# A change to a kernel

A Trainium2 kernel in Tile. Each change is traced through the code before it is run; then its result is given, and at the end why.

## The kernel

This version passes the check below.

~~~python
from collections import deque, namedtuple
from contextlib import ExitStack
import concourse.bass as bass
import concourse.tile as tile
from concourse import mybir
from concourse.bass import ts
from concourse.masks import make_identity
from concourse._compat import with_exitstack
FP = mybir.dt.float32
BF = mybir.dt.bfloat16
I32 = mybir.dt.int32
AF = mybir.ActivationFunctionType
ALU = mybir.AluOpType
AX = mybir.AxisListType
PSUM = bass.MemoryType.PSUM
P = 128
QB = 512
SUPPRESS = 20.0
EPS = 1e-5
Piece = namedtuple("Piece", "run cost")
def spans(total, step):
    return [(a, min(step, total - a)) for a in range(0, total, step)]
@with_exitstack
def tile_cross_attention_stack(ctx: ExitStack, tc: tile.TileContext, t: dict, out: bass.AP):
    nc = tc.nc
    x, cond = t["x"], t["ctx_2048"]
    _, S, C = x.shape
    _, T, CT = cond.shape
    NQ = S // P
    NC = C // P
    NCT = CT // P
    NB = S // QB
    QT = QB // P
    TCH = spans(T, P)
    NT = len(TCH)
    TBK = spans(T, 512)
    NK = len(TBK)
    TAIL, NTAIL = TBK[-1]
    masked_names = ["L0_xattn_", "L2_xattn_", "L3_xattn_"]
    NP = 17
    const = ctx.enter_context(tc.tile_pool(name="const", bufs=1))
    weights = ctx.enter_context(tc.tile_pool(name="weights", bufs=2))
    heads = ctx.enter_context(tc.tile_pool(name="heads", bufs=2))
    probs = ctx.enter_context(tc.tile_pool(name="probs", bufs=NP))
    work = ctx.enter_context(tc.tile_pool(name="work", bufs=2))
    small = ctx.enter_context(tc.tile_pool(name="small", bufs=2))
    dram = ctx.enter_context(tc.tile_pool(name="dram", bufs=1, space=bass.MemoryType.DRAM))
    ps_s = ctx.enter_context(tc.tile_pool(name="ps_s", bufs=2, space=PSUM))
    ps_b = ctx.enter_context(tc.tile_pool(name="ps_b", bufs=1, space=PSUM))
    ps_o = ctx.enter_context(tc.tile_pool(name="ps_o", bufs=1, space=PSUM))
    ps_m = ctx.enter_context(tc.tile_pool(name="ps_m", bufs=1, space=PSUM))
    ident = const.tile([P, P], FP, name="ident")
    make_identity(nc, ident)
    ones = const.tile([P, P], FP, name="ones")
    nc.vector.memset(ones, 1.0)
    xs = const.tile([P, NB, NC, QB], FP, name="xs")
    x_rows = [probs.tile([P, QT, C], FP, name="p") for _ in range(NB)]
    for b in range(NB):
        nc.scalar.dma_start(
            out=x_rows[b], in_=x[0, ts(b, QB), :].rearrange("(n p) c -> p n c", p=P)
        )
    xT_dram = [dram.tile([NB, P, NC, QB], FP, name=f"xT{l}") for l in range(4)]
    ctxT_dram = dram.tile([P, NCT, T], FP, name="ctxT")
    NL = len(masked_names)
    NTOK = 4 * NL
    def token_numbers():
        idx = const.tile([P, NTOK], I32, name="tok_idx")
        for l, name in enumerate(masked_names):
            for s, which in ((0, "A"), (2, "B")):
                nc.sync.dma_start(
                    out=idx[:, 4 * l + s : 4 * l + s + 2],
                    in_=t[name + "token_indices_" + which]
                    .rearrange("(o s) -> o s", o=1).to_broadcast((P, 2)),
                )
        tok = const.tile([P, NTOK], FP, name="tok")
        nc.vector.tensor_copy(tok, idx)
        wrap = small.tile([P, NTOK], FP, name="wrap", bufs=1)
        nc.vector.tensor_scalar(wrap, tok, 0.0, float(T), ALU.is_lt, ALU.mult)
        nc.vector.tensor_tensor(tok, tok, wrap, ALU.add)
        return tok
    def key_order(tok):
        N = NT + NTAIL
        pos = probs.tile([P, N], FP, name="p")
        nc.gpsimd.iota(
            pos[:, :NT], pattern=[[P, NT]], base=0, channel_multiplier=1,
            allow_small_or_imprecise_dtypes=True,
        )
        nc.gpsimd.iota(
            pos[:, NT:], pattern=[[1, NTAIL]], base=TAIL, channel_multiplier=0,
            allow_small_or_imprecise_dtypes=True,
        )
        square = [P, NTOK, NTOK]
        def across(v):
            return v.rearrange("p (j o) -> p j o", o=1).to_broadcast(square)
        def along(v):
            return v.rearrange("p (o i) -> p o i", o=1).to_broadcast(square)
        before = probs.tile(square, FP, name="p")
        nc.gpsimd.memset(before, 1.0)
        nc.gpsimd.affine_select(
            before, before, pattern=[[1, NTOK], [-1, NTOK]], compare_op=ALU.is_gt, fill=0.0,
            base=0, channel_multiplier=0,
        )
        pair = probs.tile(square, FP, name="p")
        first = const.tile([P, NTOK], FP, name="first")
        keep = small.tile([P, NTOK], FP, name="keep", bufs=1)
        nc.vector.tensor_tensor(pair, across(tok), along(tok), ALU.is_equal)
        nc.vector.tensor_tensor(pair, pair, before, ALU.mult)
        nc.vector.tensor_reduce(first, pair, AX.X, ALU.max)
        nc.vector.tensor_scalar(first, first, 0.0, None, ALU.is_equal)
        nc.vector.scalar_tensor_tensor(first, tok, 0.0, first, ALU.is_ge, ALU.mult)
        nc.vector.scalar_tensor_tensor(first, tok, float(T), first, ALU.is_lt, ALU.mult)
        rank = const.tile([P, NTOK], FP, name="rank")
        nc.vector.tensor_tensor(pair, along(tok), across(tok), ALU.is_lt)
        nc.vector.tensor_tensor(pair, pair, along(first), ALU.mult)
        nc.vector.tensor_reduce(rank, pair, AX.X, ALU.add)
        count = small.tile([P, 1], FP, name="count", bufs=1)
        nc.vector.tensor_reduce(count, first, AX.X, ALU.add)
        where = small.tile([P, NTOK], FP, name="where", bufs=1)
        nc.vector.tensor_tensor(where, tok, rank, ALU.subtract)
        nc.vector.tensor_tensor(where, where, first, ALU.mult)
        nc.vector.tensor_scalar(keep, first, -4.0 * T, 4.0 * T, ALU.mult, ALU.add)
        nc.vector.tensor_tensor(where, where, keep, ALU.add)
        mine = small.tile([P, NTOK], FP, name="mine", bufs=1)
        nc.vector.tensor_tensor(mine, tok, first, ALU.mult)
        wide = [P, N, NTOK]
        def tokens_of(v):
            return v.rearrange("p (o j) -> p o j", o=1).to_broadcast(wide)
        def at_positions(v):
            return v.rearrange("p (n o) -> p n o", o=1).to_broadcast(wide)
        test = probs.tile(wide, FP, name="p")
        src = const.tile([P, N], FP, name="src")
        spec = probs.tile([P, N], FP, name="p")
        place = probs.tile([P, N], FP, name="p")
        nc.vector.tensor_tensor(test, at_positions(pos), tokens_of(where), ALU.is_ge)
        nc.vector.tensor_reduce(src, test, AX.X, ALU.add)
        nc.vector.tensor_tensor(src, src, pos, ALU.add)
        nc.vector.tensor_scalar(place, pos, count, float(T), ALU.add, ALU.subtract)
        nc.vector.scalar_tensor_tensor(src, place, 0.0, src, ALU.is_lt, ALU.mult)
        nc.vector.tensor_tensor(test, at_positions(place), tokens_of(rank), ALU.is_equal)
        nc.vector.tensor_tensor(test, test, tokens_of(mine), ALU.mult)
        nc.vector.tensor_reduce(spec, test, AX.X, ALU.add)
        nc.vector.tensor_tensor(src, src, spec, ALU.add)
        rows = const.tile([P, NT], I32, name="src_rows")
        nc.vector.tensor_copy(rows, src[:, :NT])
        return rows, src[:, NT:]
    def context_slice(c, held):
        a = TCH[c][0]
        n = sum(m for _, m in TCH[c : c + 2])
        ct = work.tile([P, NCT, 2 * P], FP, name="ct", bufs=3)
        nc.sync.dma_start(out=ct[:, :, :n], in_=ctxT_dram[:, :, a : a + n])
        for d in range(len(TCH[c : c + 2])):
            held[c + d] = lambda k, d=d: ct[:, k, d * P : (d + 1) * P]
    def first_context_slice(i):
        tiles = [probs.tile([P, 2, 512], FP, name="p") for _ in range(NCT // 2)]
        a0, n0 = TBK[i]
        for c in range(4 * i, min(4 * i + 4, NT)):
            a, n = TCH[c]
            rows = probs.tile([P, CT], FP, name="p")
            nc.gpsimd.indirect_dma_start(
                out=rows[:n, :], out_offset=None, in_=cond[0],
                in_offset=bass.IndirectOffsetOnAxis(ap=src_rows[:n, c : c + 1], axis=0),
            )
            pt = ps_s.tile([P, NCT, P], FP, name="s")
            for k in range(NCT):
                nc.tensor.transpose(pt[:, k, :n], rows[:n, ts(k, P)], ident[:n, :n])
            for k, ct in zip(range(0, NCT, 2), tiles):
                to = ct[:, :, a - a0 : a - a0 + n]
                if k:
                    nc.vector.tensor_copy(to, pt[:, k : k + 2, :n])
                else:
                    nc.scalar.copy(to, pt[:, k : k + 2, :n])
        for k, ct in zip(range(0, NCT, 2), tiles):
            nc.sync.dma_start(out=ctxT_dram[:, k : k + 2, a0 : a0 + n0], in_=ct[:, :, :n0])
        return lambda c, k: tiles[k // 2][:, k % 2, TCH[c][0] - a0 : TCH[c][0] - a0 + P]
    MX, RA, RB, RE = 0, 3, 6, 9
    HALVES = (0, 64)
    max_keys = const.tile([P, P], BF, name="max_keys")
    tail_keys = [const.tile([P, NTAIL], BF, name=f"tail_keys{l}") for l in range(NL)]
    max_cols = const.tile([P, QT, P], FP, name="max_cols")
    bias_rows = const.tile([P, S], BF, name="bias_rows")
    def three_parts(src, shape, put):
        rest = src
        for i in range(2):
            part = small.tile([P, *shape], BF, name=f"part{i}")
            nc.vector.tensor_copy(part, rest)
            nc.vector.tensor_copy(put(i), part)
            less = small.tile([P, *shape], FP, name=f"less{i}")
            nc.vector.tensor_tensor(less, rest, part, ALU.subtract)
            rest = less
        nc.vector.tensor_copy(put(2), rest)
    def token_rows():
        masks = probs.tile([P, 2, NQ], FP, name="p")
        with nc.allow_non_contiguous_dma(reason="2048 values of a mask, once"):
            nc.sync.dma_start(out=masks[:, 0, :], in_=t["mask_S_fk1"].rearrange("(n p) -> p n", p=P))
            nc.sync.dma_start(out=masks[:, 1, :], in_=t["mask_S_fk0"].rearrange("(n p) -> p n", p=P))
        nc.vector.tensor_scalar(masks, masks, -1.0, 1.0, ALU.mult, ALU.add)
        nc.vector.tensor_scalar(masks, masks, -SUPPRESS, None, ALU.mult)
        nc.gpsimd.memset(max_cols, 0.0)
        parts = probs.tile([P, 6, NQ], FP, name="p")
        for m in range(2):
            three_parts(masks[:, m, :], [NQ], lambda i: parts[:, 3 * m + i, :])
        row_of = small.tile([P, 3], FP, name="row_of", bufs=1)
        for j, (r0, r1) in enumerate(((MX, RA), (RA, RB), (RB, RE))):
            for h in HALVES:
                nc.vector.tensor_reduce(
                    row_of[h : h + 64, j : j + 1], ident[h : h + 64, h + r0 : h + r1], AX.X, ALU.add
                )
        for b in range(NB):
            for h in HALVES:
                nc.vector.tensor_copy(
                    max_cols[:, :, h + RA : h + RE],
                    parts[:, :, b * QT : (b + 1) * QT].rearrange("p r q -> p q r"),
                )
            pt = ps_m.tile([P, QT, P], FP, name="pm")
            for q in range(QT):
                nc.tensor.transpose(pt[:, q, :], max_cols[:, q, :], ident)
            nc.vector.tensor_copy(bias_rows[:, ts(b, QB)], pt.rearrange("p a b -> p (a b)"))
        nc.gpsimd.memset(max_cols, 0.0)
        nc.vector.memset(max_keys, 0.0)
        for h in HALVES:
            nc.vector.memset(max_keys[h : h + RA, :], 1.0)
        for l in range(NL):
            marks = probs.tile([P, 2, NTAIL], FP, name="p")
            for to, j in ((0, 0), (1, 2)):
                nc.vector.tensor_scalar(
                    marks[:, to, :], src_tail, tok[:, 4 * l + j : 4 * l + j + 1], None,
                    ALU.is_equal,
                )
                nc.vector.scalar_tensor_tensor(
                    marks[:, to, :], src_tail, tok[:, 4 * l + j + 1 : 4 * l + j + 2],
                    marks[:, to, :], ALU.is_equal, ALU.max,
                )
            only = probs.tile([P, NTAIL], FP, name="p")
            nc.vector.tensor_tensor(only, marks[:, 0, :], marks[:, 1, :], ALU.is_gt)
            nc.vector.tensor_scalar(tail_keys[l], only, row_of[:, 1:2], row_of[:, 0:1], ALU.mult, ALU.add)
            nc.vector.scalar_tensor_tensor(
                tail_keys[l], marks[:, 1, :], row_of[:, 2:3], tail_keys[l], ALU.mult, ALU.add
            )
    bo_of = []
    with nc.allow_non_contiguous_dma(reason="columns of 256 values"):
        for name in masked_names:
            bo_of.append(const.tile([P, NC], FP, name="bo_" + name))
            nc.gpsimd.dma_start(out=bo_of[-1], in_=t[name + "bo"].rearrange("(k p) -> p k", p=P))
    normw = const.tile([P, NC], FP, name="normw")
    with nc.allow_non_contiguous_dma(reason="one column of 256 values"):
        nc.gpsimd.dma_start(out=normw, in_=t["L1_xattn_norm_w"].rearrange("(k p) -> p k", p=P))
    den_rows = const.tile([P, 2], FP, name="den_rows")
    one_row = const.tile([P, 1], FP, name="one_row")
    nc.gpsimd.memset(one_row, 0.0)
    for h, r in enumerate(HALVES):
        nc.gpsimd.tensor_copy(den_rows[:, h : h + 1], ident[:, r + 16 : r + 17])
        nc.gpsimd.memset(one_row[r : r + RA, :], 1.0)
    class Block:
        pass
    class Masked:
        BLOCKS, HEADS = 8, 2
        SUBS = [(0, 1)]
        def __init__(self, l):
            self.l, self.name = l, masked_names[l]
        def load(self, n):
            u = Block()
            u.layer, u.n = self, n
            u.kT = u.v = None
            u.wq = weights.tile([P, NC, P], FP, name="wq")
            u.wk = weights.tile([P, NCT, P], FP, name="wk", bufs=1)
            u.wv = weights.tile([P, NCT, P], FP, name="wv", bufs=1)
            for to, w in ((u.wq, "Wq"), (u.wk, "Wk"), (u.wv, "Wv")):
                nc.sync.dma_start(
                    out=to,
                    in_=t[self.name + w][:, ts(n, P)].rearrange("(k p) f -> p k f", p=P),
                )
            return u
        def load_wo(self, u):
            u.wo = weights.tile([P, C], FP, name="wo")
            nc.sync.dma_start(out=u.wo, in_=t[self.name + "Wo"][ts(u.n, P), :])
        def wo(self, u, sub):
            return u.wo
        def projections(self, u):
            def keys(c, ct):
                if u.kT is None:
                    u.kT = heads.tile([P, T], FP, name="kT")
                a, m = TCH[c]
                pk = ps_m.tile([P, QB], FP, name="pm")[:, :m]
                for k in range(NCT):
                    nc.tensor.matmul(
                        pk, u.wk[:, k, :], ct(k)[:, :m], start=(k == 0), stop=(k == NCT - 1)
                    )
                nc.scalar.copy(u.kT[:, a : a + m], pk)
            def values(c, ct):
                if u.v is None:
                    u.v = heads.tile([P, NT, P], FP, name="v")
                m = TCH[c][1]
                pv = ps_m.tile([P, QB], FP, name="pm")[:m, :P]
                for k in range(NCT):
                    nc.tensor.matmul(
                        pv, ct(k)[:, :m], u.wv[:, k, :], start=(k == 0), stop=(k == NCT - 1)
                    )
                nc.scalar.copy(u.v[:m, c, :], pv)
            return keys, values
        def own_keys(self, u):
            return []
        def own_values(self, u):
            return []
        def query_pieces(self, unit):
            xt = unit.transposed_x()
            half = QB // 2
            def queries(j):
                if j == 0:
                    unit.q = heads.tile([P, QB], FP, name="q")
                part = ts(j, half)
                pq = ps_m.tile([P, QB], FP, name="pm")[:, :half]
                for k in range(NC):
                    nc.tensor.matmul(
                        pq, unit.u.wq[:, k, :], xt[:, k, part], start=(k == 0), stop=(k == NC - 1)
                    )
                nc.scalar.mul(unit.q[:, part], pq, 64 ** -0.5)
            return [(7 + j, Piece(lambda j=j: queries(j), 1.0)) for j in range(2)]
    class Grouped:
        BLOCKS, HEADS = 4, 2
        SUBS = [(0, 1), (2, 3)]
        name = "L1_xattn_"
        OWN = 32
        ka = vs = None
        Q_PARTS = (0, 0, 0, 1, 1, 1, 2, 2)
        K_PARTS = (0, 1, 2, 0, 1, 2, 0, 1)
        def stackers(self, kind, parts):
            both = [const.tile([P, 4, 8, 16], BF, name=f"{kind}{x}") for x in "ab"]
            for x in both:
                nc.gpsimd.memset(x, 0.0)
            for j, part in enumerate(parts):
                half = 0 if part == 0 else 64
                nc.gpsimd.tensor_copy(
                    both[part // 2][:, :, j, :],
                    ident[:, half : half + 64].rearrange("p (h d) -> p h d", d=16),
                )
            return both
        def load(self, n):
            u = Block()
            u.layer, u.n = self, n
            u.kT = u.v = None
            if n == 0:
                self.sel_q = self.stackers("sel_q", self.Q_PARTS)
                self.sel_k = self.stackers("sel_k", self.K_PARTS)
                self.last_q = const.tile([P, 2, P], BF, name="last_q")
                self.last_k = const.tile([P, 4, P], BF, name="last_k")
                nc.gpsimd.memset(self.last_q, 0.0)
                nc.gpsimd.memset(self.last_k, 0.0)
                for h, r in enumerate(HALVES):
                    to = slice(r + self.OWN, r + self.OWN + 16)
                    for i in range(2):
                        j = 64 + 16 * self.SUBS[i][h]
                        nc.gpsimd.tensor_copy(self.last_q[:, i, to], ident[:, j : j + 16])
                    for g in range(4):
                        j = 64 + 16 * g
                        nc.gpsimd.tensor_copy(self.last_k[:, g, to], ident[:, j : j + 16])
                self.wk = weights.tile([P, NCT, 2, 64], FP, name="wk", bufs=1)
                self.wv = weights.tile([P, NCT, 64], FP, name="wv", bufs=1)
                for half in range(2):
                    nc.sync.dma_start(
                        out=self.wk[:, :, half, :],
                        in_=t[self.name + "wk"].rearrange("(k p) f -> p k f", p=P),
                    )
                nc.sync.dma_start(
                    out=self.wv, in_=t[self.name + "wv"].rearrange("(k p) f -> p k f", p=P)
                )
            u.wq = weights.tile([P, NC, 2, 64], FP, name="wq")
            for half in range(2):
                nc.sync.dma_start(
                    out=u.wq[:, :, half, :],
                    in_=t[self.name + "wq"][:, ts(n, 64)].rearrange("(k p) f -> p k f", p=P),
                )
            return u
        def load_wo(self, u):
            u.wo_of = weights.tile([P, 2, C], FP, name="wo")
            nc.gpsimd.memset(u.wo_of, 0.0)
            for i in range(2):
                for h, r in enumerate(HALVES):
                    j = 64 * u.n + 16 * self.SUBS[i][h]
                    nc.sync.dma_start(
                        out=u.wo_of[r : r + 16, i, :], in_=t[self.name + "wo"][j : j + 16, :]
                    )
        def wo(self, u, sub):
            return u.wo_of[:, sub, :]
        def split(self, src, a, b, scale):
            top = slice(64, P)
            nc.scalar.mul(a, src, scale)
            rest = work.tile([P, 512], FP, name="rest", bufs=1)
            less = rest[top, : src.shape[1]]
            nc.vector.scalar_tensor_tensor(
                less, src[top], scale, a[top], ALU.mult, ALU.subtract
            )
            nc.vector.tensor_copy(a[top], less)
            nc.vector.tensor_tensor(b[top], less, a[top], ALU.subtract)
        def stack(self, dst, sel, j, a, b):
            n = a.shape[1]
            ps = ps_m.tile([P, 512], FP, name="pm")
            nc.tensor.matmul(
                ps[:, :n], sel[0][:, j].rearrange("p t d -> p (t d)"), a, start=True, stop=False
            )
            nc.tensor.matmul(
                ps[:, :n], sel[1][64:, j].rearrange("p t d -> p (t d)"), b[64:],
                start=False, stop=True,
            )
            nc.vector.tensor_copy(dst, ps[:, :n])
        def projections(self, u):
            if u.n:
                return None
            def keys(c, ct):
                if self.ka is None:
                    self.ka = heads.tile([P, T], BF, name="ka", bufs=1)
                    self.kb = heads.tile([P, T], BF, name="kb", bufs=1)
                a, m = TCH[c]
                pk = ps_m.tile([P, QB], FP, name="pm")[:, :m]
                for k in range(NCT):
                    nc.tensor.matmul(
                        pk, self.wk[:, k].rearrange("p h d -> p (h d)"), ct(k)[:, :m],
                        start=(k == 0), stop=(k == NCT - 1),
                    )
                self.split(pk, self.ka[:, a : a + m], self.kb[:, a : a + m], 1.0)
            def values(c, ct):
                if self.vs is None:
                    self.vs = heads.tile([P, NT, 64], FP, name="vs", bufs=1)
                m = TCH[c][1]
                pv = ps_m.tile([P, QB], FP, name="pm")[:m, :64]
                for k in range(NCT):
                    nc.tensor.matmul(
                        pv, ct(k)[:, :m], self.wv[:, k, :], start=(k == 0), stop=(k == NCT - 1)
                    )
                nc.scalar.copy(self.vs[:m, c, :], pv)
            return keys, values
        def own_keys(self, u):
            def begin():
                u.kT = heads.tile([P, T], FP, name="kT")
                both = u.kT[:, :].bitcast(BF)
                u.k8, u.k9 = both[:, :T], both[:, T:]
            def stacked(a, n):
                if u.kT is None:
                    begin()
                self.stack(
                    u.k8[:, a : a + n], self.sel_k, u.n, self.ka[:, a : a + n],
                    self.kb[:, a : a + n],
                )
            def last(a, n):
                ps = ps_m.tile([P, 512], FP, name="pm")
                nc.tensor.matmul(
                    ps[:, :n], self.last_k[64:, u.n, :], self.kb[64:, a : a + n],
                    start=True, stop=True,
                )
                nc.scalar.activation(
                    u.k9[:, a : a + n], ps[:, :n], AF.Identity, bias=one_row
                )
            found = []
            for a, n in TBK:
                found.append(Piece(lambda a=a, n=n: stacked(a, n), n / 1000))
                found.append(Piece(lambda a=a, n=n: last(a, n), n / 2000))
            return found
        def own_values(self, u):
            def spread():
                u.v = heads.tile([P, NT, P], FP, name="v")
                nc.gpsimd.memset(u.v, 0.0)
                for r in HALVES:
                    nc.gpsimd.memset(u.v[:, :, r + 16 : r + 17], 1.0)
                    for c0, n, m in ((0, NT - 1, P), (NT - 1, 1, TCH[-1][1])):
                        nc.gpsimd.tensor_copy(
                            u.v[:m, c0 : c0 + n, r : r + 16],
                            self.vs[:m, c0 : c0 + n, ts(u.n, 16)],
                        )
            return [Piece(spread, 0.0)]
        def query_pieces(self, unit):
            u = unit.u
            found = []
            half = QB // 2
            if unit.sub == 0:
                xt = unit.transposed_x()
                def queries(j):
                    if j == 0:
                        u.qab = heads.tile([P, 2, QB], BF, name="q")
                    part = ts(j, half)
                    pq = ps_m.tile([P, QB], FP, name="pm")[:, :half]
                    for k in range(NC):
                        nc.tensor.matmul(
                            pq, u.wq[:, k].rearrange("p h d -> p (h d)"), xt[:, k, part],
                            start=(k == 0), stop=(k == NC - 1),
                        )
                    self.split(pq, u.qab[:, 0, part], u.qab[:, 1, part], 16 ** -0.5)
                found = [(7 + j, Piece(lambda j=j: queries(j), 1.0)) for j in range(2)]
            def stacked(h):
                if h == 0:
                    unit.q8 = work.tile([P, 2, QB], BF, name="q8", bufs=3)
                self.stack(
                    unit.q8[:, h, :], self.sel_q, unit.pair[h], u.qab[:, 0, :], u.qab[:, 1, :]
                )
            def last():
                ps = ps_m.tile([P, QB], FP, name="pm")
                nc.tensor.matmul(
                    ps, self.last_q[64:, unit.sub, :], u.qab[64:, 1, :], start=True, stop=True
                )
                unit.max_rows = work.tile([P, QB], BF, name="max_rows", bufs=3)
                nc.scalar.copy(unit.max_rows, ps)
            return found + [
                (10, Piece(lambda: stacked(0), 0.5)), (11, Piece(lambda: stacked(1), 0.5)),
                (12, Piece(last, 0.25)),
            ]
    layers = [Masked(0), Grouped(), Masked(1), Masked(2)]
    def first_x(b):
        pt = ps_s.tile([P, NC, QB], FP, name="s")
        for k in range(NC):
            for q in range(QT):
                nc.tensor.transpose(pt[:, k, ts(q, P)], x_rows[b][:, q, ts(k, P)], ident)
        nc.scalar.copy(xs[:, b, 0, :], pt[:, 0, :])
        nc.vector.tensor_copy(xs[:, b, 1, :], pt[:, 1, :])
    def keep(l, b):
        nc.sync.dma_start(out=xT_dram[l][b], in_=xs[:, b])
    def normalize(l, b):
        held = {}
        def squares():
            held["x"] = work.tile([P, NC, QB], FP, name="xT")
            nc.scalar.activation(held["x"], xs[:, b], AF.Square)
        def rms():
            pt = ps_m.tile([P, QB], FP, name="pm")
            for k in range(NC):
                nc.tensor.matmul(
                    pt, ones, held["x"][:, k, :], start=(k == 0), stop=(k == NC - 1)
                )
            held["rms"] = work.tile([P, QB], FP, name="rest", bufs=1)
            nc.vector.tensor_scalar(held["rms"], pt, 1.0 / C, EPS, ALU.mult, ALU.add)
            nc.scalar.activation(held["rms"], held["rms"], AF.Sqrt)
        def divide(q):
            part = ts(q, P)
            by = held["rms"][:, part]
            nc.vector.reciprocal(by, by)
            for k in range(NC):
                nc.vector.scalar_tensor_tensor(
                    held["x"][:, k, part], xs[:, b, k, part], normw[:, k : k + 1], by,
                    ALU.mult, ALU.mult,
                )
            if q == QT - 1:
                nc.sync.dma_start(out=xT_dram[l][b], in_=held["x"])
        return [
            (10, Piece(squares, 0.0)), (11, Piece(rms, 2.0)),
            *((12 + q, Piece(lambda q=q: divide(q), 0.0)) for q in range(QT)),
        ]
    def rows_out(b):
        pt = ps_s.tile([P, QT, C], FP, name="s")
        for q in range(QT):
            for k in range(NC):
                nc.tensor.transpose(pt[:, q, ts(k, P)], xs[:, b, k, ts(q, P)], ident)
        rows = work.tile([P, QT, C], FP, name="ct", bufs=3)
        half = QT // 2
        nc.scalar.copy(rows[:, :half, :], pt[:, :half, :])
        nc.vector.tensor_copy(rows[:, half:, :], pt[:, half:, :])
        for q0 in (0, half):
            nc.sync.dma_start(
                out=out[0, b * QB + q0 * P : b * QB + (q0 + half) * P, :].rearrange(
                    "(n p) c -> p n c", p=P
                ),
                in_=rows[:, q0 : q0 + half, :],
            )
    def on_all_partitions(cols, to):
        rows = dram.tile([2, P, QT], FP, name="cols", bufs=4)
        with nc.allow_non_contiguous_dma(reason="1024 values, four at a time"):
            nc.sync.dma_start(out=rows.rearrange("h p q -> p h q"), in_=cols)
        for tile_, heads_ in to:
            src = rows[heads_].rearrange("(o h) p q -> o (h p q)", o=1)
            nc.sync.dma_start(out=tile_, in_=src.to_broadcast(tile_.shape))
    class Unit:
        def __init__(self, l, u, b, sub):
            self.l, self.u, self.b, self.sub = l, u, b, sub
            self.layer = u.layer
            self.pair = self.layer.SUBS[sub]
            self.masked = isinstance(self.layer, Masked)
            self.p = [None] * NT
        @staticmethod
        def rows(h):
            return slice(64 * h, 64 * h + 64)
        def transposed_x(self):
            if self.masked and self.u.n == 0:
                return xs[:, self.b]
            xt = work.tile([P, NC, QB], FP, name="xT")
            nc.sync.dma_start(out=xt, in_=xT_dram[self.l][self.b])
            return xt
        def scores(self, c, spare):
            if self.masked:
                self.masked_scores(c)
            else:
                self.grouped_scores(c, spare)
        def masked_scores(self, c):
            a, m = TCH[c]
            s = ps_s.tile([P, 2, QB], FP, name="s")
            for h in range(2):
                r = self.rows(h)
                nc.tensor.matmul(
                    s[:m, h, :], self.u.kT[r, a : a + m], self.q[r, :],
                    start=True, stop=(a != TAIL),
                )
            if a == TAIL:
                for h in range(2):
                    r = self.rows(h)
                    nc.tensor.matmul(
                        s[:m, h, :], tail_keys[self.layer.l][r, :], bias_rows[r, ts(self.b, QB)],
                        start=False, stop=True,
                    )
            p = self.p[c] = probs.tile([P, 2, QB], FP, name="p")
            nc.scalar.copy(p[:m], s[:m])
            if c == 1:
                self.top = work.tile([P, 2, QB], FP, name="top", bufs=1)
                nc.vector.tensor_tensor(self.top, s, self.p[0], ALU.max)
            elif c:
                nc.vector.tensor_tensor(self.top[:m], s[:m], self.top[:m], ALU.max)
        def grouped_scores(self, i, spare):
            if i == 0:
                self.top = small.tile([P, 2, QT, NK], FP, name="row_top")
            s = spare()
            full = QT * (NK - 1)
            if i < full:
                q, k = divmod(i, NK - 1)
                todo = [(q, *TBK[k], 0)]
            else:
                todo = [(q, TAIL, NTAIL, q * NTAIL) for q in range(QT)]
            for q, a, n, at in todo:
                for h in range(2):
                    nc.tensor.matmul(
                        s[:, h, at : at + n], self.q8[:, h, ts(q, P)], self.u.k8[:, a : a + n],
                        start=True, stop=True,
                    )
            if i < full:
                nc.vector.tensor_reduce(self.top[:, :, q, k : k + 1], s, AX.X, ALU.max)
            else:
                nc.vector.tensor_reduce(
                    self.top[:, :, :, NK - 1],
                    s[:, :, : QT * NTAIL].rearrange("p h (q k) -> p h q k", k=NTAIL),
                    AX.X, ALU.max,
                )
        def maxima(self):
            ntop = self.ntop = small.tile([P, 2, QT], FP, name="ntop")
            if self.masked:
                pt = ps_s.tile([P, 2, QT, P], FP, name="s")
                for h in range(2):
                    for q in range(QT):
                        nc.tensor.transpose(pt[:, h, q, :], self.top[:, h, ts(q, P)], ident)
                nc.vector.tensor_reduce(ntop, pt, AX.X, ALU.max, negate=True)
            else:
                nc.vector.tensor_reduce(ntop, self.top, AX.X, ALU.max, negate=True)
                by_half = max_cols.rearrange("p q (h c) -> p h q c", h=2)
                three_parts(ntop, [2, QT], lambda i: by_half[:, :, :, MX + i])
        def maxima_spread(self):
            if self.masked:
                self.less = ps_b.tile([P, 2, QB], FP, name="b")
                for h in range(2):
                    for q in range(QT):
                        nc.tensor.transpose(
                            self.less[:, h, ts(q, P)],
                            self.ntop[:, h, q : q + 1].to_broadcast((P, P)), ident,
                        )
                return
            pt = ps_s.tile([P, QT, P], FP, name="s")
            for q in range(QT):
                nc.tensor.transpose(pt[:, q, :], max_cols[:, q, :], ident)
            rows = pt.rearrange("p a b -> p (a b)")
            for r in HALVES:
                nc.vector.tensor_copy(self.max_rows[r : r + RA, :], rows[r : r + RA, :])
        def subtract(self, c):
            if self.masked:
                m = TCH[c][1]
                nc.vector.tensor_tensor(self.p[c][:m], self.p[c][:m], self.less[:m], ALU.add)
        def exp(self, c, spare):
            u = self.u
            a, m = TCH[c]
            if self.masked:
                p = self.p[c]
                nc.scalar.activation(p[:m], p[:m], AF.Exp)
                if c == 0:
                    self.sums = work.tile([P, 2, QB], FP, name="sums")
                    nc.gpsimd.tensor_copy(self.sums, p)
                else:
                    nc.gpsimd.tensor_tensor(self.sums[:m], self.sums[:m], p[:m], ALU.add)
                return
            s = spare()
            for h in range(2):
                nc.tensor.matmul(
                    s[:m, h, :], u.k8[:, a : a + m], self.q8[:, h, :], start=True, stop=False
                )
            for h in range(2):
                r = self.rows(h)
                nc.tensor.matmul(
                    s[:m, h, :], u.k9[r, a : a + m], self.max_rows[r, :], start=False, stop=True
                )
            p = self.p[c] = probs.tile([P, 2, QB], FP, name="p")
            nc.scalar.activation(p[:m], s[:m], AF.Exp)
        def values(self, c):
            u = self.u
            _, m = TCH[c]
            if c == 0:
                self.po = ps_o.tile([P, QB], FP, name="po")
            for h in range(2):
                r = self.rows(h)
                nc.tensor.matmul(
                    self.po[r, :], u.v[:m, c, r], self.p[c][:m, h, :],
                    start=(c == 0), stop=(c == NT - 1),
                )
            if c == NT - 1:
                self.oT = work.tile([P, QB], FP, name="oT", bufs=1)
                nc.scalar.copy(self.oT, self.po)
        @property
        def last(self):
            return self.sub == len(self.layer.SUBS) - 1
        def denominators(self, h):
            if h == 0:
                self.rden = small.tile([P, 2, QT], FP, name="rden")
            rden = self.rden
            if self.masked:
                pt = ps_m.tile([P, QT, P], FP, name="pm")
                for q in range(QT):
                    nc.tensor.transpose(pt[:, q, :], self.sums[:, h, ts(q, P)], ident)
                nc.vector.tensor_reduce(rden[:, h, :], pt, AX.X, ALU.add)
                if h == 0:
                    return
                nc.vector.reciprocal(rden, rden)
            else:
                pd = ps_m.tile([P, QT, 2], FP, name="pm")
                for q in range(QT):
                    nc.tensor.matmul(
                        pd[:, q, :], self.oT[:, ts(q, P)], den_rows, start=True, stop=True
                    )
                nc.vector.reciprocal(rden, pd.rearrange("p q h -> p h q"))
            by = work.tile([P, P, QT], FP, name="by", bufs=1)
            on_all_partitions(
                rden,
                [(by[self.rows(h)].rearrange("r p q -> r (p q)"), slice(h, h + 1)) for h in range(2)],
            )
            self.by = by.rearrange("r p q -> r q p")
        def divide(self):
            oT = self.oT.rearrange("r (q p) -> r q p", p=P)
            nc.gpsimd.tensor_tensor(oT, oT, self.by, ALU.mult)
        def project(self, k):
            py = ps_m.tile([P, QB], FP, name="pm")
            wo = self.layer.wo(self.u, self.sub)
            nc.tensor.matmul(py, wo[:, ts(k, P)], self.oT, start=True, stop=True)
            to = xs[:, self.b, k, :]
            if self.masked and self.u.n == self.layer.BLOCKS - 1:
                bo = bo_of[self.layer.l][:, k : k + 1]
                nc.vector.scalar_tensor_tensor(to, py, bo, to, ALU.add, ALU.add)
            else:
                nc.vector.tensor_tensor(to, py, to, ALU.add)
        def finish(self):
            found = [(1 + h, Piece(lambda h=h: self.denominators(h), 0.5)) for h in range(2)]
            if not self.masked:
                found = [(1, Piece(lambda: self.denominators(0), 1.0))]
            found.append((6, Piece(self.divide, 0.0)))
            return found + [(8 + k, Piece(lambda k=k: self.project(k), 1.0)) for k in range(NC)]
    blocks = [(l, n) for l, layer in enumerate(layers) for n in range(layer.BLOCKS)]
    tok = token_numbers()
    made = {(0, 0): layers[0].load(0)}
    src_rows, src_tail = key_order(tok)
    units = []
    for i, (l, n) in enumerate(blocks):
        for b in range(NB):
            for sub in range(len(layers[l].SUBS)):
                units.append((i, b, sub))
    of = {}
    def unit_of(k):
        if k not in of:
            i, b, sub = units[k]
            of[k] = Unit(blocks[i][0], made[blocks[i]], b, sub)
        return of[k]
    for b in range(NB):
        first_x(b)
        keep(0, b)
        if b == 0:
            for _, piece in layers[0].query_pieces(unit_of(0)):
                piece.run()
    keys, values = layers[0].projections(made[0, 0])
    for i in range(NK):
        ct = first_context_slice(i)
        for c in range(4 * i, min(4 * i + 4, NT)):
            keys(c, lambda k: ct(c, k))
            values(c, lambda k: ct(c, k))
    layers[0].load_wo(made[0, 0])
    class Pieces:
        def __init__(self):
            self.fill, self.later = deque(), deque()
            self.due = {}
            self.credit = 0.0
        def at(self, step, found):
            for steps, piece in found:
                self.due.setdefault(step + steps, []).append(piece)
        def step(self, step, share, cost):
            self.credit = max(min(self.credit + share - cost, 1.5), -1.5)
            for piece in self.due.pop(step, ()):
                piece.run()
                self.credit -= piece.cost
            while self.fill and self.credit >= self.fill[0].cost / 2:
                piece = self.fill.popleft()
                piece.run()
                self.credit -= piece.cost
        def release(self):
            self.fill.extend(self.later)
            self.later.clear()
        def flush(self):
            self.release()
            while self.fill:
                self.fill.popleft().run()
        def left(self):
            return sum(piece.cost for queue in (self.fill, self.later) for piece in queue)
    pieces = Pieces()
    def start_block(i):
        if i + 1 == len(blocks):
            return
        l, n = blocks[i + 1]
        layer = layers[l]
        nxt = made[l, n] = layer.load(n)
        loads, held = deque(), {}
        def chunks(make, cost):
            def piece(c):
                make(c, held[c])
                if (c % 2 or c == NT - 1) and loads:
                    loads.popleft()()
            loads.extend(lambda c=c: context_slice(c, held) for c in range(0, NT, 2))
            return [Piece(lambda c=c: piece(c), cost(TCH[c][1])) for c in range(NT)]
        makers = layer.projections(nxt)
        first, second = [], []
        if makers:
            first = chunks(makers[0], lambda m: m / P)
            second = chunks(makers[1], lambda m: 1.0)
            for _ in range(3):
                loads.popleft()()
        first += layer.own_keys(nxt)
        second += layer.own_values(nxt)
        grouped = i and not isinstance(layers[blocks[i - 1][0]], Masked)
        (pieces.later if grouped else pieces.fill).extend(first)
        pieces.later.extend(second)
    def after(k):
        i, b, _ = units[k]
        l, n = blocks[i]
        if n + 1 < layers[l].BLOCKS or not of[k].last:
            return []
        if l + 1 == len(layers):
            return [(10, Piece(lambda: rows_out(b), 1.0))]
        if isinstance(layers[l + 1], Masked):
            return [(10, Piece(lambda: keep(l + 1, b), 0.0))]
        return normalize(l + 1, b)
    DELAY, LAG = 2, 1
    N = len(units) * NT
    turn = 0
    for step in range(N + NT + DELAY + LAG + 16):
        ka, ca = divmod(step, NT)
        kb, cb = divmod(step - NT - DELAY, NT)
        kv, cv = divmod(step - NT - DELAY - LAG, NT)
        scoring = unit_of(ka) if ka < len(units) else None
        exping = of[kb] if 0 <= kb < len(units) else None
        valuing = of[kv] if 0 <= kv < len(units) else None
        if scoring:
            i, b, sub = units[ka]
            place = b * len(scoring.layer.SUBS) + sub
            if place == ca == 0:
                pieces.flush()
                start_block(i)
            if place == 2 and ca == 0 and i + 1 < len(blocks):
                layers[blocks[i + 1][0]].load_wo(made[blocks[i + 1]])
        top = of[ka - 1] if 0 < ka <= len(units) and ca < 2 else None
        three = not (scoring and scoring.masked) and not (exping and exping.masked)
        def spare():
            nonlocal turn
            turn += 1
            if three and turn % 3 == 0:
                return ps_b.tile([P, 2, QB], FP, name="b")
            return ps_s.tile([P, 2, QB], FP, name="s")
        if step == 3:
            token_rows()
        if exping:
            exping.subtract(cb)
        if scoring:
            scoring.scores(ca, spare)
        if exping:
            exping.exp(cb, spare)
        if top and ca == 0:
            top.maxima()
        if valuing:
            valuing.values(cv)
        if top and ca == 1:
            top.maxima_spread()
        if scoring and ca == 5 and ka + 1 < len(units):
            ahead = unit_of(ka + 1)
            pieces.at(step - ca, ahead.layer.query_pieces(ahead))
        if valuing and cv == NT - 1:
            pieces.at(step, valuing.finish() + after(kv))
            if units[kv + 1 : kv + 2] and units[kv + 1][0] != units[kv][0]:
                pieces.release()
        share = 0.0
        if scoring:
            units_left = NB * len(scoring.layer.SUBS) - place - ca / NT
            own = 7.0 if scoring.masked else 4.6
            share = (pieces.left() + own * units_left) / (NT * units_left)
        pieces.step(step, share, 1.0 if top and top.masked else 0.0)
    last = {}
    order = mybir.DependencyInfo(mybir.DependencyClass.NoSync, mybir.DependencyReason.DATA)
    for ins in nc.cur_bb.bb.instructions:
        if ins.engine in (nc.tensor.engine, nc.scalar.engine, nc.vector.engine):
            if ins.engine in last:
                tc.add_manual_dep(ins, last[ins.engine].name, order, reason="written order")
            last[ins.engine] = ins
_PARTS = {
    "L0_xattn_": ["Wq", "Wk", "Wv", "Wo", "bo", "token_indices_A", "token_indices_B"],
    "L1_xattn_": ["wq", "wk", "wv", "wo", "norm_w"],
    "L2_xattn_": ["Wq", "Wk", "Wv", "Wo", "bo", "token_indices_A", "token_indices_B"],
    "L3_xattn_": ["Wq", "Wk", "Wv", "Wo", "bo", "token_indices_A", "token_indices_B"],
}
_INS = ["x", "ctx_2048", "mask_S_fk1", "mask_S_fk0"] + [p + n for p, ns in _PARTS.items() for n in ns]
def kernel(**inputs):
    import numpy as _np
    import concourse.bacc as _bacc
    import concourse.tile as _tile
    from concourse import mybir as _mybir
    from concourse.bass_utils import run_bass_kernel_spmd as _run
    nc = _bacc.Bacc("TRN2", target_bir_lowering=False, num_devices=1)
    arrays, aps = {}, {}
    for name in _INS:
        a = _np.ascontiguousarray(inputs[name])
        arrays[f"in_{name}_dram"] = a
        aps[name] = nc.dram_tensor(
            f"in_{name}_dram", a.shape, _mybir.dt.from_np(a.dtype), kind="ExternalInput"
        ).ap()
    shape = arrays["in_x_dram"].shape
    out = nc.dram_tensor("out_0_dram", shape, _mybir.dt.float32, kind="ExternalOutput").ap()
    with _tile.TileContext(nc) as tc:
        tile_cross_attention_stack(tc, aps, out)
    r = _run(nc, [arrays], core_ids=[0])
    return r.results[0]["out_0_dram"]
~~~

## The check

Each version is built for the chip and then run in the instruction-level simulator with its race detector on. The run must end, and the outputs must be finite and agree with the reference within bounds. A version can fail by a data race, a semaphore race, a deadlock, NaN or inf, wrong values, a read of memory that it has not written, or a refusal by the build. The simulator fills memory that was never written with NaN and refuses most reads of bytes that still belong to an earlier tile. Tile gives a tile its slot at its first write; tiles of one tag take their slots in the order in which the code first writes them, while other ready work may be reordered; a deadlock over slots is found when the kernel is built.

## Change 1, to the kernel above

~~~diff
--- before.py
+++ after.py
@@ -37,7 +37,7 @@
     NK = len(TBK)
     TAIL, NTAIL = TBK[-1]
     masked_names = ["L0_xattn_", "L2_xattn_", "L3_xattn_"]
-    NP = 17
+    NP = 19
     const = ctx.enter_context(tc.tile_pool(name="const", bufs=1))
     weights = ctx.enter_context(tc.tile_pool(name="weights", bufs=2))
     heads = ctx.enter_context(tc.tile_pool(name="heads", bufs=2))
@@ -537,8 +537,8 @@
             if q == QT - 1:
                 nc.sync.dma_start(out=xT_dram[l][b], in_=held["x"])
         return [
-            (10, Piece(squares, 0.0)), (11, Piece(rms, 2.0)),
-            *((12 + q, Piece(lambda q=q: divide(q), 0.0)) for q in range(QT)),
+            (9, Piece(squares, 0.0)), (10, Piece(rms, 2.0)),
+            *((11 + q, Piece(lambda q=q: divide(q), 0.0)) for q in range(QT)),
         ]
     def rows_out(b):
         pt = ps_s.tile([P, QT, C], FP, name="s")
@@ -556,6 +556,8 @@
                 ),
                 in_=rows[:, q0 : q0 + half, :],
             )
+    def columns(q):
+        return slice(q, QB, QT)
     def on_all_partitions(cols, to):
         rows = dram.tile([2, P, QT], FP, name="cols", bufs=4)
         with nc.allow_non_contiguous_dma(reason="1024 values, four at a time"):
@@ -637,8 +639,12 @@
                 pt = ps_s.tile([P, 2, QT, P], FP, name="s")
                 for h in range(2):
                     for q in range(QT):
-                        nc.tensor.transpose(pt[:, h, q, :], self.top[:, h, ts(q, P)], ident)
+                        nc.tensor.transpose(pt[:, h, q, :], self.top[:, h, columns(q)], ident)
                 nc.vector.tensor_reduce(ntop, pt, AX.X, ALU.max, negate=True)
+                self.spread = work.tile([P, 2, QB], FP, name="spread", bufs=1)
+                on_all_partitions(
+                    ntop, [(self.spread.rearrange("n h q -> n (h q)"), slice(0, 2))]
+                )
             else:
                 nc.vector.tensor_reduce(ntop, self.top, AX.X, ALU.max, negate=True)
                 by_half = max_cols.rearrange("p q (h c) -> p h q c", h=2)
@@ -646,12 +652,7 @@
         def maxima_spread(self):
             if self.masked:
                 self.less = ps_b.tile([P, 2, QB], FP, name="b")
-                for h in range(2):
-                    for q in range(QT):
-                        nc.tensor.transpose(
-                            self.less[:, h, ts(q, P)],
-                            self.ntop[:, h, q : q + 1].to_broadcast((P, P)), ident,
-                        )
+                nc.scalar.copy(self.less, self.spread)
                 return
             pt = ps_s.tile([P, QT, P], FP, name="s")
             for q in range(QT):
@@ -711,7 +712,7 @@
             if self.masked:
                 pt = ps_m.tile([P, QT, P], FP, name="pm")
                 for q in range(QT):
-                    nc.tensor.transpose(pt[:, q, :], self.sums[:, h, ts(q, P)], ident)
+                    nc.tensor.transpose(pt[:, q, :], self.sums[:, h, columns(q)], ident)
                 nc.vector.tensor_reduce(rden[:, h, :], pt, AX.X, ALU.add)
                 if h == 0:
                     return
@@ -720,18 +721,15 @@
                 pd = ps_m.tile([P, QT, 2], FP, name="pm")
                 for q in range(QT):
                     nc.tensor.matmul(
-                        pd[:, q, :], self.oT[:, ts(q, P)], den_rows, start=True, stop=True
+                        pd[:, q, :], self.oT[:, columns(q)], den_rows, start=True, stop=True
                     )
                 nc.vector.reciprocal(rden, pd.rearrange("p q h -> p h q"))
-            by = work.tile([P, P, QT], FP, name="by", bufs=1)
+            self.by = work.tile([P, QB], FP, name="by", bufs=1)
             on_all_partitions(
-                rden,
-                [(by[self.rows(h)].rearrange("r p q -> r (p q)"), slice(h, h + 1)) for h in range(2)],
+                rden, [(self.by[self.rows(h)], slice(h, h + 1)) for h in range(2)]
             )
-            self.by = by.rearrange("r p q -> r q p")
         def divide(self):
-            oT = self.oT.rearrange("r (q p) -> r q p", p=P)
-            nc.gpsimd.tensor_tensor(oT, oT, self.by, ALU.mult)
+            nc.gpsimd.tensor_tensor(self.oT, self.oT, self.by, ALU.mult)
         def project(self, k):
             py = ps_m.tile([P, QB], FP, name="pm")
             wo = self.layer.wo(self.u, self.sub)
@@ -746,8 +744,8 @@
             found = [(1 + h, Piece(lambda h=h: self.denominators(h), 0.5)) for h in range(2)]
             if not self.masked:
                 found = [(1, Piece(lambda: self.denominators(0), 1.0))]
-            found.append((6, Piece(self.divide, 0.0)))
-            return found + [(8 + k, Piece(lambda k=k: self.project(k), 1.0)) for k in range(NC)]
+            found.append((5, Piece(self.divide, 0.0)))
+            return found + [(7 + k, Piece(lambda k=k: self.project(k), 1.0)) for k in range(NC)]
     blocks = [(l, n) for l, layer in enumerate(layers) for n in range(layer.BLOCKS)]
     tok = token_numbers()
     made = {(0, 0): layers[0].load(0)}
@@ -835,11 +833,11 @@
         if n + 1 < layers[l].BLOCKS or not of[k].last:
             return []
         if l + 1 == len(layers):
-            return [(10, Piece(lambda: rows_out(b), 1.0))]
+            return [(9, Piece(lambda: rows_out(b), 1.0))]
         if isinstance(layers[l + 1], Masked):
-            return [(10, Piece(lambda: keep(l + 1, b), 0.0))]
+            return [(9, Piece(lambda: keep(l + 1, b), 0.0))]
         return normalize(l + 1, b)
-    DELAY, LAG = 2, 1
+    DELAY, LAG = 4, 1
     N = len(units) * NT
     turn = 0
     for step in range(N + NT + DELAY + LAG + 16):
@@ -857,7 +855,7 @@
                 start_block(i)
             if place == 2 and ca == 0 and i + 1 < len(blocks):
                 layers[blocks[i + 1][0]].load_wo(made[blocks[i + 1]])
-        top = of[ka - 1] if 0 < ka <= len(units) and ca < 2 else None
+        top = of[ka - 1] if 0 < ka <= len(units) and ca < DELAY else None
         three = not (scoring and scoring.masked) and not (exping and exping.masked)
         def spare():
             nonlocal turn
@@ -877,7 +875,7 @@
             top.maxima()
         if valuing:
             valuing.values(cv)
-        if top and ca == 1:
+        if top and ca == DELAY - 1:
             top.maxima_spread()
         if scoring and ca == 5 and ka + 1 < len(units):
             ahead = unit_of(ka + 1)
@@ -889,9 +887,9 @@
         share = 0.0
         if scoring:
             units_left = NB * len(scoring.layer.SUBS) - place - ca / NT
-            own = 7.0 if scoring.masked else 4.6
+            own = 6.0 if scoring.masked else 4.6
             share = (pieces.left() + own * units_left) / (NT * units_left)
-        pieces.step(step, share, 1.0 if top and top.masked else 0.0)
+        pieces.step(step, share, 1.0 if top and top.masked and ca == 0 else 0.0)
     last = {}
     order = mybir.DependencyInfo(mybir.DependencyClass.NoSync, mybir.DependencyReason.DATA)
     for ins in nc.cur_bb.bb.instructions:
~~~

### Trace

1. The hunks in order.
 - `NP` 17 → 19: two more `p` slots.
 - `normalize`: pieces move from 10, 11, 12..15 to 9, 10, 11..14; they touch tags `xT`, `rest`, `pm` and `xT_dram[l][b]`.
 - `columns(q)`: slice with step QT over QB.
 - `maxima`: strided transposes of `top`; new `spread` tile (`work`, bufs=1), filled through DRAM `cols`.
 - `maxima_spread`: eight transposes become a ScalarE copy into the `b` banks.
 - `denominators`: strided reads of `sums` and `oT`; `by` becomes [P, QB].
 - `divide`: plain operands.
 - `finish`: divide 6 → 5, project 8 → 7.
 - `after`: 10 → 9.
 - `DELAY` 2 → 4; `top` lives for ca < 4; spread at ca == 3.
 - `own` 7.0 → 6.0; the cost of 1.0 is charged only at ca == 0.

2. The sizes. S is 2048 ("2048 values of a mask") and QB is 512, so NB = 4 and QT = 4. `stop=(a != TAIL)` and the grouped split of `full = QT * (NK - 1)` steps plus one tail step give NT = 4(NK-1)+1. Query pieces run up to step 12 of a unit and must end before the next unit scores, so NT ≥ 13. A masked `p` tile is written at step w and read by `values` at w+NT+DELAY+LAG, after that step's new `p` write. So NT+DELAY+LAG+1 tiles are live. With the passing code's 17 slots and DELAY 2, NT ≤ 13; at 17 the ScalarE copy would wait on an `exp` behind it in the written order. Hence NT = 13.

3. Are 19 slots enough? 13+4+1+1 = 19, exactly the live count. Closed by `NP = 19`.

4. Does the space hold? C = 256 follows from the `[P, QT, C]` rows and the two `xs` copies in `first_x`. NCT is not printed; 4 makes `ct` 4096 bytes like `rows_out`. With a = NTAIL, bytes per partition: const 29780+10a, weights 10240, heads 39168+12a, probs 19×4096 = 77824, work 52224 (spread included), small about 1000. The sum is 210236+22a before padding. `wide` fits a 4096-byte slot for a ≤ 72, giving at most 211820 plus a few hundred of padding, against about 208 KiB. It is tight but under on these values; the exact a and NCT are not shown, so no refusal is claimed.

5. Is the layout of the broadcast right? `pt[:, h, q, n]` takes `top` column 4n+q. After the reduce, `ntop[p, h, q]` is the maximum for query 4p+q. `cols` stores h, p, q contiguously, so the flat index in one h is 4p+q, the query number. `spread[n, h, query]` then matches `p[c]` in `subtract`. For `rden` the same holds, and `by[r, query]` matches `oT[r, query]`. The mapping holds for masked and grouped units.

6. Are the operands legal? `nc.scalar.copy(self.less, self.spread)` writes fp32 into PSUM, which the Trainium skill's PSUM page allows for ScalarE with 4-byte dtypes. GpSimd's `divide` touches only SBUF. Strided transposes read fp32 from SBUF by a free-dimension step; partitions still come from dim 0.

7. Is `less` overwritten early in the single `b` slot? Unit k writes it at (k+1)·13+3 and reads it in `subtract` from (k+1)·13+4 to (k+2)·13+3. The next unit's copy is also at ca 3 of that last step, but `exping.subtract(cb)` is written above `top.maxima_spread()`. Grouped use of `b` is barred by `three` while a masked unit is exping.

8. Do other rotating tiles survive DELAY 4?
 - `q8` and `max_rows` (3 slots): unit j writes at (j-1)·13+10 and +12; unit j-3 is last read at (j-1)·13+3.
 - `sums`: last read at (k+2)·13+6, and unit k+2 writes at (k+3)·13+4.
 - `oT`: written at (k+2)·13+4, projected at +11 and +12, next written at (k+3)·13+4.
 - `kT` after a grouped block goes through `pieces.later`, released at the last `values`.

9. When does valuing end now? `kv, cv = divmod(step - NT - DELAY - LAG, NT)` with cv = 12 gives step = 13k+13+5+12 = 13k+30 = (k+2)·13+4. Before it was 13k+28. So the end moved by two steps, while every follow-up piece moved back by only one.

10. Does the later end of `normalize` meet any reader? The last block of layer 0 is block 7, units 28..31. For b = 0, k = 28: valuing ends at 13·28+30 = 394, and `normalize(1, 0)` is queued from there. `squares` runs at 403, `rms` at 404, `divide(0..3)` at 405..408. The store `nc.sync.dma_start(out=xT_dram[l][b], in_=held["x"])` is guarded by `q == QT - 1`, so it is traced at step 408.

11. Who reads `xT_dram[1][0]` first? Unit 32 is layer 1, b = 0, sub 0. Its `query_pieces` is called when ka = 31 and ca == 5: step 31·13+5 = 408. Inside it, `xt = unit.transposed_x()` is evaluated at once, not in the deferred `queries`. The layer is not masked, so `nc.sync.dma_start(out=xt, in_=xT_dram[self.l][self.b])` is traced right there.

12. Which comes first within step 408? `if scoring and ca == 5` stands above `pieces.step(step, share, ...)`, and the store happens inside `self.due.pop(step, ())`. The load is therefore traced before the only store of `xT_dram[1][0]`; `keep` writes index 1 nowhere. In the kernel before the change the last divide fell at 13·28+28+15 = 407, one step ahead of the load. Tile derives dependencies from traced accesses, so the load has no earlier write to wait for, and the later store becomes write-after-read. The data is missing on every schedule.

13. Do the other batches have the same fault? For b = 1, k = 29, the store is at 421; its load is traced during unit 33 at 33·13+5 = 434, later. b = 2 and 3 have more room. Masked layers take `xs[:, self.b]` when n is 0, with projections done by (k+2)·13+12. Only b = 0 of layer 1 is hit.

14. Could `rest` jam as well? `rms` to `divide(3)` holds it over 404..408, and the query splits are at 410 and 411. Key splits sit at the front of block 7's fill, about half a cost unit per step, so they end well before 404. No jam is seen.

15. Weighing: the broadcast, the slots and the lifetimes hold, and space is close but not shown to overflow. The certain fault is the load of `xT_dram[1][0]` at step 408 ahead of its first write. It should show first as a read of a DRAM tile never written; NaN in the layer 1 queries would be its consequence if the read itself were let through.

Verdict before the run: it reads memory that it has not written, or goes out of bounds (chance of passing: 5 in 100).

### Result

The version produced NaN or inf.

~~~text
NonfiniteError: xT1_104 has 131072 nan elements, 100%
~~~

## Trying a fix

Step 12 found it, on the step numbers of 10 and 11. `xT1_104` is the DRAM tile `xT1`, and 131072 = 128·2·512 is exactly one batch of it, 100% unwritten when unit 32 loads `xT_dram[1][0]` at step 408. A repair must trace that load after the store.

~~~diff
--- before.py
+++ after.py
@@ -878,5 +878,5 @@
         if top and ca == DELAY - 1:
             top.maxima_spread()
-        if scoring and ca == 5 and ka + 1 < len(units):
+        if scoring and ca == 6 and ka + 1 < len(units):
             ahead = unit_of(ka + 1)
             pieces.at(step - ca, ahead.layer.query_pieces(ahead))
~~~

The load of `xT_dram[1][0]` moves to step 409, behind the store at 408, so Tile orders it after that store. `step - ca` keeps the query pieces at 7 and 8, still behind the load. The two `xT` slots rotate in the same order, and no space or credit changes. The failing version reached execution, which speaks against overflow or a slot deadlock. The remaining risk is a fault in a later layer that the NaN hid. Chance of passing: 88 in 100.

The patched version passed the check.

The run confirms that the load at `ca == 6`, traced behind the store at 408, passes in the simulator; the patched version was not run on a chip. It cures the fault and keeps all of change 1. It gives up one step of lead between every load of `xt` and its first query piece. Starting the pieces of `normalize` one step earlier was another place to try, but no run tested that.

## Why change 1 failed

The two runs bear out the deciding rule: Tile orders a read only behind writes traced before it, so a load written above the only store has no writer to wait for. Before the change, one step of margin protected these lines, and nothing else did. A chip would be harmed too: the load would fetch whatever that DRAM held, since no completion semaphore of the store could precede it. Not run.

The trace in hindsight. The verdict was right about the cause. Steps 10 to 12 decided it, and 394, 407 and 408 recount correctly.

Step 15 holds in that the fault shows first at the read of the DRAM slice never written, not in a layer 1 query. Only the class differs from the verdict's: the result is filed as NaN or inf.

Step 9 is false in "every follow-up piece moved back by only one": the `denominators` pieces stay at 1 and 2. The pieces that decide the fault, those of `normalize`, did move by one.

Step 2 is false in "must end before the next unit scores" for the piece at 12. `last` creates `max_rows`, first needed by `maxima_spread`; `stacked(1)` at 11 only requires NT ≥ 12. The form 4(NK-1)+1 still gives 13.

Step 5 is false in "`pt[:, h, q, n]` takes `top` column 4n+q": a transpose puts the columns of `top` on the partitions of `pt`, so `pt[p, h, q, n]` holds row n, column 4p+q of `top`. The reduce runs over n, and the step's `ntop[p, h, q]` for query 4p+q is right.

Step 14 rested on an estimate of credit ("about half a cost unit per step"), and step 4 on unprinted NCT and NTAIL. The patched version passed, which settles the space, slot and layout doubts in the simulator.

To carry over. When a pipeline delay grows and follow-up pieces are moved back by less, recompute the step of the last store and of its first load. If the load falls on an earlier step than the store, it reads data that is not there yet. If both land on one step, check which call the loop body writes first.
